# A change to a kernel

A Trainium2 kernel in raw Bass. Each change is traced through the code before it is run; then its result is given, and at the end why.

## The inputs

The reference program's inputs, by name, type and shape:

~~~text
L0_attn_x: float32 [4, 1024, 128]
L0_attn_in_proj_w: float32 [512, 128]
L0_attn_A_log: float32 [256, 16]
L0_attn_B_mat: float32 [256, 16]
L0_attn_C_mat: float32 [256, 16]
L0_attn_out_proj_w: float32 [128, 256]
L0_attn_ln_w: float32 [128]
L0_attn_ln_b: float32 [128]
L0_ffn_gate_w: float32 [128, 8]
L0_ffn_gate_b: float32 [8]
L0_ffn_w1: float32 [8, 128, 256]
L0_ffn_b1: float32 [8, 256]
L0_ffn_w2: float32 [8, 256, 128]
L0_ffn_b2: float32 [8, 128]
L1_attn_Wq: float32 [8, 128, 128]
L1_attn_Wk: float32 [8, 128, 128]
L1_attn_Wv: float32 [8, 128, 128]
L1_ffn_router_w: float32 [64, 128]
L1_ffn_correction_bias: float32 [64]
L1_ffn_up_w: float32 [64, 128, 64]
L1_ffn_down_w: float32 [64, 64, 128]
L1_ffn_shared_up_w: float32 [128, 256]
L1_ffn_shared_down_w: float32 [256, 128]
L2_attn_in_proj_w: float32 [512, 128]
L2_attn_conv_w: float32 [256, 1, 4]
L2_attn_conv_b: float32 [256]
L2_attn_x_proj_w: float32 [33, 256]
L2_attn_A_log: float32 [16]
L2_attn_D: float32 [256]
L2_attn_out_proj_w: float32 [128, 256]
L2_ffn_router_w: float32 [8, 128]
L2_ffn_W1: float32 [8, 128, 512]
L2_ffn_b1: float32 [8, 512]
L2_ffn_W2: float32 [8, 512, 128]
L2_ffn_b2: float32 [8, 128]
L3_attn_W_qkvb: float32 [3088, 128]
L3_attn_W_o: float32 [128, 1024]
L3_attn_ln_g: float32 [128]
L3_attn_ln_b: float32 [128]
L3_ffn_gate_w: float32 [128, 8]
L3_ffn_experts: float32 [8, 128, 128]
~~~

## The kernel

This version passes the check below. Parts that the changes do not touch are left out, as marked.

~~~python
import concourse.bass as bass
from concourse import mybir
from contextlib import ExitStack
F32 = mybir.dt.float32
BF16 = mybir.dt.bfloat16
U32 = mybir.dt.uint32
ALU = mybir.AluOpType
ACT = mybir.ActivationFunctionType
AX = mybir.AxisListType
P = 128
BATCH, SEQ, C = 4, 1024, 128
T = BATCH * SEQ
# ... lines 13 to 20 left out
    def __init__(self, eng, sem, base=0):
        self.eng, self.sem, self.base, self.n = eng, sem, base, 0
    def link(self, ins):
        self.n += 1
        ins.then_inc(self.sem, 1)
        self.eng.wait_ge(self.sem, self.base + self.n)
def bcast(ap, n):
    return ap.unsqueeze(len(ap.shape)).to_broadcast(list(ap.shape) + [n])
# ... lines 29 to 41 left out
    def sem(self, name):
        self.sems.append(self.nc.alloc_semaphore(f"{self.name}_{name}"))
        return self.sems[-1]
# ... lines 45 to 100 left out
def mixer_and_top2(nc, X, XN, XT, ident, x_dram, in_proj_w, A_log, B_mat, C_mat, out_proj_w, ln_w, ln_b, gate_w, gate_b, w1, b1, w2, b2):
# ... lines 102 to 106 left out
    E, H = w1.shape[0], w1.shape[2]
    HT = H // P
    NH = E * HT
    TPB = SEQ // P
    GPB = SEQ // GROUP
    HB, RB, CB = 5, 3, 6
# ... lines 113 to 133 left out
    with Stage(nc, "mix") as s:
# ... lines 135 to 138 left out
        decay = s.sb("decay", [P, 1])
# ... lines 140 to 146 left out
        S = s.sb("S", [P, NSEG, ROW])
# ... lines 148 to 175 left out
        cb = s.sb("cb", [P, CB, GROUP])
# ... lines 177 to 196 left out
        with nc.Block() as block:
# ... lines 198 to 352 left out
            def _(act):
                def take_inputs(b, k):
                    if b:
                        act.wait_ge(scanned, b)
                    for half in range(2):
                        n = 8 * b + 2 * k + half
                        act.wait_ge(pj_mm, n + 1)
                        nc.scalar.activation(xs[:, k, half * GROUP:(half + 1) * GROUP], pj[n % 2][:], ACT.Copy).then_inc(pj_used, 1)
# ... lines 361 to 366 left out
                def deviation_in(b):
                    act.wait_ge(ivar_ready, b + 1)
                    nc.scalar.activation(idev[:], ivar[:], ACT.Sqrt, bias=eps2[:], scale=1.0 + LN_EPS).then_inc(istd_ready, 1)
# ... lines 370 to 372 left out
                def take_norm(b, g):
                    act.wait_ge(tr_mm, tr_use["norm", b, g] + 1)
                    nc.scalar.activation(XT[:, (b * GPB + g) * GROUP:(b * GPB + g + 1) * GROUP], tr[:], ACT.Identity,
                                         bias=aff[:, 1:2], scale=aff[:, 0:1]).then_inc(tr_free, 1)
                def take_turned(b, g):
                    act.wait_ge(tr_mm, tr_use["in", b, g] + 1)
                    nc.scalar.activation(XT[:, (b * GPB + g) * GROUP:(b * GPB + g + 1) * GROUP], tr[:], ACT.Copy).then_inc(tr_free, 1)
                def exponentials(b):
                    act.wait_ge(shifted, b + 1)
                    nc.scalar.activation(ex[:], lg[:], ACT.Exp).then_inc(ex_ready, 1)
                def take_weights(b):
# ... lines 384 to 386 left out
                    for g in range(GPB):
                        act.wait_ge(wt_mm, GPB * b + g + 1)
                        nc.scalar.activation(wT[:, b % 2, g * GROUP:(g + 1) * GROUP], po[g][0:E, :], ACT.Copy).then_inc(wt_copied, 1)
# ... lines 390 to 395 left out
                def take_out(n):
# ... lines 397 to 399 left out
                    nc.scalar.activation(oT[:, n % 2], acc[:], ACT.Copy).then_inc(o_copied, 1)
                def spread_out(n):
                    act.wait_ge(tr_mm, tr_use["out", n] + 1)
                    nc.scalar.activation(XN[:, n * TPG:(n + 1) * TPG].rearrange("p t c -> p (t c)"), tr[:], ACT.Copy).then_inc(tr_free, 1)
# ... lines 404 to 436 left out
                nc.scalar.activation(wiT[:], pj[0][:], ACT.Copy).then_inc(w_copied, 1)
                nc.scalar.activation(woT[:].rearrange("p k c -> p (k c)"), pj[1][:, 0:CT * P], ACT.Copy).then_inc(w_copied, 1)
                act.wait_ge(w_copied, 2)
                act.wait_ge(c_in, 48)
                nc.scalar.activation(al[:], al[:], ACT.Exp).then_inc(exp_ready, 1)
# ... lines 442 to 466 left out
            def _(pool):
                def weigh(J):
# ... lines 469 to 474 left out
                    nc.gpsimd.tensor_tensor(h[:, J % HB], r[:, J % RB], cb[:, n % CB], ALU.mult).then_inc(h_ready, 1)
# ... lines 476 to 497 left out
            def _(dve):
                c = Chain(dve, ch)
                tt, ts, stt, redu = nc.vector.tensor_tensor, nc.vector.tensor_scalar, nc.vector.scalar_tensor_tensor, nc.vector.tensor_reduce
                def correct(b, k, d, many):
# ... lines 502 to 512 left out
                    L = limS[:].rearrange("p k d -> p (k d)")[:, bass.ds(n, 1)]
# ... lines 514 to 520 left out
                    stt(gk, q[:, lead:steps, 1], w, gk, ALU.mult, ALU.add).then_inc(fix[b], 1)
# ... lines 522 to 537 left out
                def take_masks(b):
# ... lines 539 to 545 left out
                    stt(one[:], count[:], 1.0, bit[:], ALU.is_equal, ALU.mult).then_inc(ch, 1)
                    stt(many[:], count[:], 1.5, bit[:], ALU.is_gt, ALU.mult).then_inc(ch, 1)
# ... lines 548 to 555 left out
                def statistics_in(b):
# ... lines 557 to 566 left out
                    stt(ivar[:], ivar[:], 1.0 / C, idev[:], ALU.mult, ALU.add).then_inc(ivar_ready, 1)
# ... lines 568 to 599 left out
                def add_mixed(b):
# ... lines 601 to 614 left out
                    stt(var[:], var[:], 1.0 / C, dev[:], ALU.mult, ALU.add).then_inc(var_ready, 1)
# ... lines 616 to 621 left out
                def route(b):
# ... lines 623 to 625 left out
                    tt(lg[:], lg[:], red[:].to_broadcast([P, TPB, E]), ALU.subtract).then_inc(shifted, 1)
# ... lines 627 to 631 left out
                    stt(lg[:], rank[:], 1.5, ex[:], ALU.is_lt, ALU.mult).then_inc(w_ready, 1)
# ... lines 633 to 689 left out
def relu_attention(nc, X, XN, XT, ident, Wq, Wk, Wv):
# ... lines 691 to 697 left out
    with Stage(nc, "attn") as s:
# ... lines 699 to 721 left out
        with nc.Block() as block:
# ... lines 723 to 804 left out
            def _(act):
                norm.root(act)
                act.wait_ge(w_mm, 1)
                nc.scalar.activation(wvT[:, 0:4].rearrange("p h c -> p (h c)"), sc[2][:], ACT.Copy).then_inc(w_copied, 1)
                nc.scalar.activation(wvT[:, 4:8].rearrange("p h c -> p (h c)"), sc[3][:], ACT.Copy).then_inc(w_copied, 1)
                for g in range(NG):
                    norm.take(act, g)
                with act.Fori(0, BATCH) as b:
                    with act.Fori(0, H // 2) as h2:
                        for par in range(2):
# ... lines 815 to 817 left out
                            nc.scalar.activation(q[:, par, GROUP:], qp[1][:], ACT.Copy).then_inc(q_act, 1)
                            act.wait_ge(v_mm, hh * 2 + 2)
                            nc.scalar.activation(v[:, par, TPG:].rearrange("p k c -> p (k c)"), sc[3][:], ACT.Copy).then_inc(v_act, 1)
                            for k, blk in enumerate(BLOCKS):
                                if not blk[4]:
                                    act.wait_ge(s_mm, hh * NB + (k + 1))
                                    nc.scalar.activation(sim[:, par, k], sc[k % SC][:], ACT.Relu, scale=1.0 / SEQ).then_inc(sim_act, 1)
                    act.wait_ge(sums_done, b + 1)
                    nc.scalar.activation(o[:, GROUP:], op[1][:], ACT.Copy).then_inc(o_act, 1)
# ... lines 827 to 855 left out
def moe_grouped(nc, X, XN, XT, ident, router_w, bias, up_w, down_w, shared_up, shared_down):
    E, I = router_w.shape[0], up_w.shape[2]
# ... lines 858 to 865 left out
    HB, RB, CB = 6, 4, 8
# ... lines 867 to 871 left out
    with Stage(nc, "grp") as s:
# ... lines 873 to 885 left out
        cb = s.sb("cb", [P, CB, GROUP])
# ... lines 887 to 892 left out
        rw_in, bias_in, w_in, made, rwT_mm, rwT_ready, logits_mm, sg_ready, c_ready, ct_mm, ct_ready = (s.sem(n) for n in (
            "rw_in", "bias_in", "w_in", "made", "rwT_mm", "rwT_ready", "logits_mm", "sg_ready", "c_ready", "ct_mm", "ct_ready"))
# ... lines 895 to 899 left out
        with nc.Block() as block:
            @block.sync
            def _(sp):
# ... lines 903 to 906 left out
                sp.dma_start(bs[:], bias.rearrange("(a e) -> a e", a=1).to_broadcast([P, E])).then_inc(bias_in, 16)
# ... lines 908 to 912 left out
                for g in range(NG):
                    sp.wait_ge(ct_out[g], 16)
                    for j in range(NR):
# ... lines 916 to 920 left out
                        for a in range(EPT):
                            src = cT_dram[EPT * j + a:EPT * j + a + 1, g * GROUP:(g + 1) * GROUP].to_broadcast([I, GROUP])
                            sp.dma_start(cb[a * I:(a + 1) * I, n % CB], src).then_inc(cb_in[n % CB], 16)
# ... lines 924 to 988 left out
            def _(act):
                def take_weights(g):
# ... lines 991 to 993 left out
                    nc.scalar.activation(cT[:, g % 2], lx[g % 2][0:E, :], ACT.Copy).then_inc(ct_ready, 1)
# ... lines 995 to 1004 left out
                def take_out(g):
# ... lines 1006 to 1008 left out
                    nc.scalar.activation(oT[:, g % 2], po[g % 2][:], ACT.Copy).then_inc(o_copied, 1)
                act.wait_ge(rwT_mm, 1)
                nc.scalar.activation(rwT[:], tr[0][:, 0:E], ACT.Copy).then_inc(rwT_ready, 1)
# ... lines 1012 to 1033 left out
            def _(dve):
                c = Chain(dve, ch)
                tt, ts, stt, red = nc.vector.tensor_tensor, nc.vector.tensor_scalar, nc.vector.scalar_tensor_tensor, nc.vector.tensor_reduce
# ... lines 1037 to 1040 left out
                def rank_step(a, b):
                    for q in range(a, b):
                        other = m1[:, :, q:q + 1]
                        if q:
                            c.link(tt(tmp[:, :, :q], other.to_broadcast([P, TPG, q]), m1[:, :, :q], ALU.is_gt))
                            c.link(tt(rank[:, :, :q], rank[:, :, :q], tmp[:, :, :q], ALU.add))
                        if q < G - 1:
                            c.link(tt(tmp[:, :, q + 1:], other.to_broadcast([P, TPG, G - 1 - q]), m1[:, :, q + 1:], ALU.is_ge))
                            c.link(tt(rank[:, :, q + 1:], rank[:, :, q + 1:], tmp[:, :, q + 1:], ALU.add))
                def route_step(g, k):
                    sg_ = sg[:, g * TPG:(g + 1) * TPG]
                    thr = top[:, :, K - 1:K].to_broadcast([P, TPG, E])
                    if k == 0:
                        dve.wait_ge(sg_ready, g + 1)
                        c.link(tt(sfc[:], sg_, bs[:].unsqueeze(1).to_broadcast([P, TPG, E]), ALU.add))
                        c.link(red(flat(m1), grp(sfc), AX.X, ALU.max))
                    elif k == 1:
                        c.link(tt(grp(eq), grp(sfc), bcast(flat(m1), EG), ALU.is_equal))
                        c.link(red(flat(cnt), grp(eq), AX.X, ALU.add))
                    elif k == 2:
                        c.link(stt(flat(v2), flat(eq), -BIG, flat(sfc), ALU.mult, ALU.add))
# ... lines 1062 to 1070 left out
                    elif k == 8:
                        c.link(ts(rank[:], rank[:], TOPG - 0.5, None, ALU.is_lt))
                        c.link(tt(grp(v2), grp(sfc), bcast(flat(rank), EG), ALU.mult))
# ... lines 1074 to 1086 left out
                    elif k == 11:
                        c.link(tt(v2[:], v2[:], one[:].to_broadcast([P, TPG, E]), ALU.add))
                        c.link(stt(flat(v2), flat(v2), K + 0.5, flat(eq), ALU.is_lt, ALU.mult))
# ... lines 1090 to 1094 left out
                    elif k == 13:
                        c.link(nc.vector.reciprocal(one[:], one[:]))
                        c.link(tt(gt[:], gt[:], one[:].to_broadcast([P, TPG, E]), ALU.mult))
                        c.link(ts(gt[:], gt[:], 2.5, None, ALU.mult))
                        dve.sem_inc(c_ready, 1)
                def weigh(J):
# ... lines 1101 to 1103 left out
                    if j < NR:
# ... lines 1105 to 1107 left out
                        tt(h[:, J % HB], sq[:, J % RB], cb[:, n % CB], ALU.mult).then_inc(h_done, 1)
# ... lines 1109 to 1128 left out
def selective_scan(nc, X, XN, XT, ident, in_proj_w, conv_w, conv_b, x_proj_w, A_log, D, out_proj_w):
    DI, TAPS = conv_w.shape[0], conv_w.shape[2]
    CT = DI // P
    N = A_log.shape[0]
    PAD = TAPS - 1
    L = 64
    TPB = SEQ // P
    HALF = P // L
# ... lines 1137 to 1142 left out
    with Stage(nc, "ssm") as s:
# ... lines 1144 to 1153 left out
        negA = s.sb("negA", [P, N])
        negArow = s.sb("negArow", [P, 1])
        le = s.sb("le", [P, P])
        after = s.sb("after", [P, P])
        ones = s.sb("ones", [P, P])
        halves = s.sb("halves", [P, TPB, HALF])
        steps = s.sb("steps", [P, 8])
        low1 = s.sb("low1", [P, 1])
        low2 = s.sb("low2", [P, 1])
        own = s.sb("own", [P, CPG, L])
        selC = s.sb("selC", [P, N, P], BF16)
        selR = s.sb("selR", [P, HALF, P], BF16)
# ... lines 1166 to 1171 left out
        Bt = s.sb("Bt", [P, 2, TPB, N])
        VV = s.sb("VV", [P, TPB, P])
        dsb = s.sb("dsb", [P, GROUP])
        wa = s.sb("wa", [P, TPB, N])
        W2 = s.sb("W2", [P, TPB, HALF, N])
# ... lines 1177 to 1183 left out
        b1 = s.sb("b1", [P, GROUP], BF16)
        q1 = s.sb("q1", [P, GROUP])
        C3 = s.sb("C3", [P, 2, GROUP], BF16)
        E = s.sb("E", [P, 2, GROUP])
# ... lines 1188 to 1192 left out
        sm = s.ps("sm")
        tp = [s.ps(f"tp{k}") for k in range(2)]
        acc = s.ps("acc")
        cb = [s.ps(f"cb{k}") for k in range(2)]
        w_in, c_in, w_mm, w_copied, wx_ready, made, padded, negA_ready = (s.sem(n) for n in (
            "w_in", "c_in", "w_mm", "w_copied", "wx_ready", "made", "padded", "negA_ready"))
# ... lines 1199 to 1206 stand in the diff
            "E_ready", "EB_ready", "bc_mm", "G_ready", "sum_mm", "Mt_ready", "y_mm", "y_ready", "out_mm", "x_added", "vector_chain", "scalar_chain"))
        yt_half, Hg_ready = s.sem("yt_half"), s.sem("Hg_ready")
        norm = Norm(nc, s, X, XN, XT, ident, tp)
        def by_parity(ap):
            return ap.rearrange("p (i h t) -> p h i t", h=HALF, t=L)
        with nc.Block() as block:
            @block.sync
            def _(sp):
# ... lines 1215 to 1220 left out
                sp.dma_start(negA[:], A_log.rearrange("(a n) -> a n", a=1).to_broadcast([P, N])).then_inc(c_in, 16)
# ... lines 1222 to 1224 left out
            def _(pool):
# ... lines 1226 to 1229 left out
                nc.gpsimd.memset(halves[:], 1.0).then_inc(made, 1)
# ... lines 1231 to 1233 left out
                nc.gpsimd.memset(selC[:], 0.0).then_inc(made, 1)
# ... lines 1235 to 1240 left out
                keep(halves[:, :, 0], [[0, TPB]], L - 1, -1)
                keep(halves[:, :, 1], [[0, TPB]], -L, 1)
# ... lines 1243 to 1248 left out
                nc.gpsimd.memset(halves[:, TPB - 1, 1:2], 0.0).then_inc(made, 1)
                for part in range(3):
                    pool.wait_ge(made, 19 + 4 * part)
                    for h in range(HALF):
                        base = -(h * 4 * N + part * N)
                        nc.gpsimd.affine_select(out=selC[:, :, h * L:(h + 1) * L], in_=selC[:, :, h * L:(h + 1) * L], compare_op=ALU.not_equal, fill=1.0,
# ... lines 1255 to 1257 left out
                def front(b):
                    pool.wait_ge(delta_ready, b + 1)
                    if b:
                        pool.wait_ge(inc_mm, 2 * b)
                    nc.gpsimd.tensor_tensor(VV[:], le[:].unsqueeze(1).to_broadcast([P, TPB, P]), bcast(delta[:, b % 2], P), ALU.mult).then_inc(VV_ready, 1)
                    for g in range(2):
                        pool.wait_ge(ed_done, 2 * b + g + 1)
                        nc.gpsimd.tensor_tensor(ed[:, g], ed[:, g], own[:].rearrange("p c t -> p (c t)"), ALU.mult).then_inc(own_done, 1)
                def states(b):
                    for n in range(N):
                        k = b * N + n
                        pool.wait_ge(E_ready, k + 1)
                        if k >= 2:
                            pool.wait_ge(G_ready, k - 1)
                        nc.gpsimd.tensor_tensor(EB[:, n % 2].rearrange("p (i t) -> p i t", t=L), E[:, n % 2].rearrange("p (i t) -> p i t", t=L),
                                                bcast(Bt[:, b % 2, :, n], L), ALU.mult).then_inc(EB_ready, 1)
                pool.wait_ge(B_ready, 1)
# ... lines 1275 to 1280 left out
            def _(pe):
# ... lines 1282 to 1293 left out
                def project(b, n):
                    k, half = divmod(n, 2)
                    m = b * 8 + n
                    if m >= 2:
                        pe.wait_ge(pj_copied, m - 1)
                    if b >= 2 and n == 4:
# ... lines 1300 to 1305 stand in the diff
                    if b:
                        pe.wait_ge(row_mm, 2 * b)
                        pe.wait_ge(cd_ready, 2 * b)
                    for i in range(TPB):
                        for k in range(CT):
                            ins = nc.tensor.matmul(sm[:, i * ROW:(i + 1) * ROW], xc[:, b, k, i * P:(i + 1) * P], wxT[:, k], start=(k == 0), stop=(k == CT - 1))
                    ins.then_inc(raw_mm, 1)
                    if b >= 2:
                        pe.wait_ge(y_ready, CT * (b - 1))
                    for h in range(HALF):
                        for k in range(CT):
                            ins = nc.tensor.matmul(tp[0][h * L:(h + 1) * L, :].rearrange("p (i t) -> p i t", t=L), wxC[:, k], by_parity(xc[:, b, k])[:, h],
                                                   start=(k == 0), stop=(k == CT - 1))
                    ins.then_inc(C_mm, 1)
# ... lines 1320 to 1326 stand in the diff
                            for k in range(CT):
                                ins = nc.tensor.transpose(tp[(u + 1) % 2][:, (i * CT + k) * P:(i * CT + k + 1) * P],
                                                          xc[:, b, k, (2 * u + i) * P:(2 * u + i + 1) * P], ident[:])
                        ins.then_inc(x_mm, 1)
                    if b == 0:
                        pe.wait_ge(made, 18)
                    pe.wait_ge(delta_ready, b + 1)
                    pe.wait_ge(B_ready, b + 1)
                    nc.tensor.matmul(sm[:, TPB * ROW:TPB * ROW + TPB], after[:], delta[:, par], start=True, stop=True).then_inc(suf_mm, 1)
                    pe.wait_ge(VV_ready, b + 1)
                    pe.wait_ge(x_copied, 8 * (b + 1) - 2)
                    for h in range(HALF):
                        ins = nc.tensor.matmul(tp[1][:], after[:], VV[:, :, h * L:(h + 1) * L], start=(h == 0), stop=(h == HALF - 1))
                    ins.then_inc(diff_mm, 1)
                    pe.wait_ge(x_copied, 8 * (b + 1))
                    nc.tensor.matmul(tp[0][:], ones[:], VV[:, 0:4].rearrange("p i t -> p (i t)"), start=True, stop=True).then_inc(inc_mm, 1)
                    pe.wait_ge(wa_done, b + 1)
                    pe.wait_ge(B_ready, b + 1)
                    nc.tensor.matmul(sm[:], ones[:], VV[:, 4:8].rearrange("p i t -> p (i t)"), start=True, stop=True).then_inc(inc_mm, 1)
                    pe.wait_ge(W2_ready, b + 1)
                    pe.wait_ge(diff_copied, b + 1)
                    for k in range(CT):
                        rows = tp[1][:, k * N * CPB:(k + 1) * N * CPB].rearrange("p (n c) -> p c n", c=CPB)
                        for i in range(TPB):
                            w = xtok[:, par, i, k * P:(k + 1) * P]
                            if i < TPB - 1:
                                ins = nc.tensor.matmul(rows[:, 2 * i + 1:2 * i + 3], w, W2[:, i], start=True, stop=True)
                            else:
                                nc.tensor.matmul(rows[:, CPB - 1:CPB], w, W2[:, i, 0:1], start=True, stop=True)
                                ins = nc.tensor.matmul(rows[:, 0:1], w, W2[:, i, 1:2], start=True, stop=True)
                    ins.then_inc(S_mm, 1)
                    pe.wait_ge(ed_done, 2 * b + 2)
                    pe.wait_ge(pa_done, 2 * b + 2)
                    for g in range(2):
                        m = 2 * b + g
                        pe.wait_ge(C_ready, b + 1)
                        for h in range(HALF):
# ... lines 1364 to 1369 stand in the diff
                    pe.wait_ge(Hg_ready, CT * (b + 1))
                    for g in range(2):
                        for k in range(CT):
                            ins = nc.tensor.transpose(tp[1][:, (g * CT + k) * P:(g * CT + k + 1) * P], Hg[:, g, k].rearrange("p c n -> p (c n)"), ident[:])
                    ins.then_inc(h_mm, 1)
                def turned_states(b, k, g):
# ... lines 1376 to 1383 left out
                    o = tp[g]
# ... lines 1385 to 1400 left out
                def beside(b, n):
                    if b + 2 < BATCH and n in IN_AT:
                        project(b + 2, IN_AT.index(n))
                    if b >= 0 and n in TURN_AT:
                        turned_states(b, *divmod(TURN_AT.index(n), 2))
                    if b >= 0:
# ... lines 1407 to 1428 stand in the diff
                front(0)
                for b in range(BATCH):
                    states(b)
                    if b + 1 < BATCH:
                        front(b + 1)
                for k in range(CT):
# ... lines 1435 to 1439 left out
            def _(act):
                norm.root(act)
                act.wait_ge(c_in, 16 * (4 + P // N))
                nc.scalar.activation(negA[:], negA[:], ACT.Exp).then_inc(ach, 1)
                nc.scalar.activation(negArow[:], negArow[:], ACT.Exp).then_inc(ach, 1)
                act.wait_ge(w_mm, 1)
                nc.scalar.activation(wiT[:], pj[0][:], ACT.Copy).then_inc(w_copied, 1)
                nc.scalar.activation(woT[:].rearrange("p k c -> p (k c)"), pj[1][:, 0:CT * P], ACT.Copy).then_inc(w_copied, 1)
                nc.scalar.activation(wxT[:], sm[:, 0:CT * P].rearrange("p (k c) -> p k c", c=P)[:, :, 0:ROW], ACT.Copy).then_inc(w_copied, 1)
# ... lines 1449 to 1451 left out
                def take_x(b, n):
# ... lines 1453 to 1456 left out
                    nc.scalar.activation(xin[:, b % 2, k, PAD + half * GROUP:PAD + (half + 1) * GROUP], pj[n % 2][:], ACT.Copy).then_inc(pj_copied, 1)
# ... lines 1458 to 1460 left out
                        act.wait_ge(pj_mm, b * 8 + n + 1)
                        if b >= 2:
                            act.wait_ge(y_ready, CT * (b - 1))
                        nc.scalar.activation(z[:, b % 2, k - CT, half * GROUP:(half + 1) * GROUP], pj[n % 2][:], ACT.Silu).then_inc(pj_copied, 1)
                def take_conv(b):
# ... lines 1466 to 1471 stand in the diff
                    act.wait_ge(raw_mm, b + 1)
                    if b:
                        act.wait_ge(delta_ready, b)
                    nc.scalar.activation(e1[:], raw[:, :, 0], ACT.Abs).then_inc(abs_done, 1)
                    act.wait_ge(abs_done, b + 1)
                    nc.scalar.activation(e1[:], e1[:], ACT.Exp, scale=-1.0).then_inc(exp_done, 1)
                    act.wait_ge(exp_done, b + 1)
                    nc.scalar.activation(e1[:], e1[:], ACT.Ln, bias=1.0).then_inc(ln_done, 1)
                    act.wait_ge(delta_ready, b + 1)
                    if b >= 2:
                        act.wait_ge(y_mm, 4 * (b - 1))
                    for u in range(4):
                        act.wait_ge(x_mm, 4 * b + u + 1)
# ... lines 1485 to 1496 stand in the diff
                    for g in range(2):
                        act.wait_ge(inc_mm, 2 * b + g + 1)
                        act.wait_ge(pa_done, 2 * b + g + 1)
                        nc.scalar.activation(ed[:, g], (tp[0] if g == 0 else sm)[:], ACT.Exp, scale=negArow[:]).then_inc(ed_done, 1)
                    act.wait_ge(pa_done, 2 * b + 2)
# ... lines 1502 to 1518 stand in the diff
                for n in range(4):
                    take_x(0, n)
                take_z(0)
                take_conv(0)
                front(0)
# ... lines 1524 to 1529 left out
            def _(dve):
                c = Chain(dve, ch)
                tt, ts, stt = nc.vector.tensor_tensor, nc.vector.tensor_scalar, nc.vector.scalar_tensor_tensor
                norm.vector(dve)
                dve.wait_ge(ach, 2)
                ts(negA[:], negA[:], -1.0, None, ALU.mult).then_inc(negA_ready, 1)
# ... lines 1536 to 1538 left out
                nc.vector.tensor_copy(wxC[:, :, 0:3 * N].rearrange("p k (a n) -> p k a n", a=3),
                                      wxT[:, :, 1 + N:].unsqueeze(2).to_broadcast([P, CT, 3, N])).then_inc(wx_ready, 2)
                dve.wait_ge(made, 15)
                c.link(tt(low1[:], steps[:, 4:5], steps[:, 1:2], ALU.subtract))
                c.link(tt(low1[:], low1[:], steps[:, 5:6], ALU.subtract))
# ... lines 1544 to 1546 left out
                def conv(b, step):
# ... lines 1548 to 1553 left out
                        return
                    ins = stt(o, xin[:, par, k, j:j + SEQ], cw[:, k, j:j + 1], o, ALU.mult, ALU.add)
                    if j < TAPS - 1:
                        c.link(ins)
                    else:
                        ins.then_inc(conv_done, 1)
# ... lines 1560 to 1578 stand in the diff
                        dve.wait_ge(inc_mm, 2 * b + g + 1)
# ... lines 1580 to 1589 stand in the diff
                        nc.vector.tensor_tensor_scan(H[:, k].rearrange("p n c -> p (n c)"), Pd[:].rearrange("p n c -> p (n c)"),
                                                     tp[1][:, k * N * CPB:(k + 1) * N * CPB], 0.0, ALU.mult, ALU.add).then_inc(H_ready, 1)
                    if b:
                        dve.wait_ge(h_mm, b)
                    for k in range(CT):
                        dve.wait_ge(H_ready, CT * b + k + 1)
                        nc.vector.tensor_copy(Hg[:, :, k].rearrange("p g c n -> p g n c"), H[:, k].rearrange("p n (g c) -> p g n c", g=2)).then_inc(Hg_ready, 1)
                    for g in range(2):
                        dve.wait_ge(row_mm, 2 * b + g + 1)
                        dve.wait_ge(own_done, 2 * b + g + 1)
                        tt(cd[:, par, g], (sm if g == 0 else tp[0])[:], ed[:, g], ALU.mult).then_inc(cd_ready, 1)
                def states(b):
                    for n in range(N):
                        k = b * N + n
                        dve.wait_ge(EB_ready, k + 1)
                        dve.wait_ge(bc_mm, k + 1)
                        if k >= 2:
                            dve.wait_ge(sum_mm, k - 1)
                        tt(G[:, n % 2], cb[n % 2][:], EB[:, n % 2], ALU.mult).then_inc(G_ready, 1)
                        beside(b - 1, n)
                def mask(b):
# ... lines 1611 to 1613 left out
                    tt(Mt[:].rearrange("p i (h t) -> p i h t", h=HALF), acc[:].rearrange("p (i t) -> p i t", t=L).unsqueeze(2).to_broadcast([P, TPB, HALF, L]),
                       le[:].rearrange("p (h t) -> p h t", h=HALF).unsqueeze(1).to_broadcast([P, TPB, HALF, L]), ALU.mult).then_inc(Mt_ready, 1)
                def skip(b, k, g):
# ... lines 1617 to 1619 left out
                    stt(yt[:, k, at], xc[:, b, k, at], Ds[:, k:k + 1], tp[g][:], ALU.mult, ALU.add).then_inc(yt_half, 1)
# ... lines 1621 to 1651 left out
def capacity_route(nc, X, XN, XT, ident, router_w, idx, capacity, prefetch):
    E = router_w.shape[0]
    with Stage(nc, "route") as s:
# ... lines 1655 to 1660 left out
        before = s.sb("before", [P, P])
# ... lines 1662 to 1666 left out
        rw_in, made, rwT_mm, rwT_ready, logits_mm, shifted, exp_ready, prob_ready, pb_mm, pb_ready = (s.sem(n) for n in (
            "rw_in", "made", "rwT_mm", "rwT_ready", "logits_mm", "shifted", "exp_ready", "prob_ready", "pb_mm", "pb_ready"))
# ... lines 1669 to 1671 left out
        with nc.Block() as block:
# ... lines 1673 to 1686 left out
            def _(pe):
# ... lines 1688 to 1701 left out
                for i in range(NT):
# ... lines 1703 to 1705 left out
                    nc.tensor.transpose(bank[2 + g % 2][:, k * P:(k + 1) * P], prob[:, i].to_broadcast([P, P]), ident[:]).then_inc(pb_mm, 1)
# ... lines 1707 to 1718 left out
            def _(act):
                act.wait_ge(rwT_mm, 1)
                nc.scalar.activation(rwT[:], bank[0][:, 0:E], ACT.Copy).then_inc(rwT_ready, 1)
# ... lines 1722 to 1725 left out
                nc.scalar.activation(ex[:], lg[:], ACT.Exp).then_inc(exp_ready, 1)
                for g in range(NG):
                    act.wait_ge(pb_mm, TPG * (g + 1))
                    nc.scalar.activation(pb[:, g * GROUP:(g + 1) * GROUP], bank[2 + g % 2][:], ACT.Copy).then_inc(pb_ready, 1)
                act.wait_ge(cnt_mm, NT)
                for k in range(NG):
                    nc.scalar.activation(cnt[:, k * GROUP:(k + 1) * GROUP], bank[k][0:E, :], ACT.Copy).then_inc(cnt_ready, 1)
                act.wait_ge(cnt_ready, NG)
            @block.vector
            def _(dve):
                c = Chain(dve, ch)
                tt, ts, stt, redu = nc.vector.tensor_tensor, nc.vector.tensor_scalar, nc.vector.scalar_tensor_tensor, nc.vector.tensor_reduce
# ... lines 1738 to 1741 left out
                tt(lg[:], lg[:], red[:].to_broadcast([P, NT, E]), ALU.subtract).then_inc(shifted, 1)
# ... lines 1743 to 1751 left out
                for i in range(NT):
# ... lines 1753 to 1759 left out
                    stt(ahead[:, i % 2, a:b], pb[:, a:b], p_i, before[:], ALU.subtract, ALU.is_lt).then_inc(ahead_ready, 1)
# ... lines 1761 to 1765 left out
                c.link(tt(tmp[:], hot[:], first[:].unsqueeze(1).to_broadcast([P, NT, E]), ALU.mult))
# ... lines 1767 to 1778 left out
def moe_capacity(nc, X, XN, XT, ident, idx, ys_dram, load_next, router_w, W1, b1, W2, b2):
    E, F = W1.shape[0], W1.shape[2]
# ... lines 1781 to 1789 left out
    with Stage(nc, "cap") as s:
        w1 = s.sb("w1", [P, E, F])
        w2 = s.sb("w2", [P, E * KT, C])
        b1s = s.sb("b1", [P, E * KT])
# ... lines 1794 to 1796 left out
        def prefetch(sp):
            sp.dma_start(w1[:], W1.rearrange("e c f -> c e f")).then_inc(w_in, 16)
            sp.dma_start(b1s[:], b1.rearrange("e (k p) -> p (e k)", p=P)).then_inc(w_in, 16)
            sp.dma_start(w2[:], W2.rearrange("e (k p) c -> p (e k) c", p=P)).then_inc(w_in, 16)
# ... lines 1801 to 1810 left out
        with Stage(nc, "experts") as s1:
# ... lines 1812 to 1817 left out
            sent, x_mm, xT_copied, up_mm, relu_done, dn_mm, yT_ready, bk_mm, yo_ready = (s1.sem(n) for n in (
                "sent", "x_mm", "xT_copied", "up_mm", "relu_done", "dn_mm", "yT_ready", "bk_mm", "yo_ready"))
# ... lines 1820 to 1822 left out
            with nc.Block() as block:
# ... lines 1824 to 1829 left out
                def _(sp):
                    def load(e):
                        if e >= 3:
                            sp.wait_ge(x_mm, 2 * (e - 2))
# ... lines 1834 to 1852 left out
                def _(pe):
                    def turn_in(U):
# ... lines 1855 to 1861 left out
                        ins.then_inc(x_mm, 1)
# ... lines 1863 to 1917 left out
                def _(dve):
                    def take_in(U):
                        e, a, n = UNITS[U]
                        dve.wait_ge(x_mm, U - ND + 1)
# ... lines 1922 to 1938 left out
def delta_rule(nc, X, XN, XT, ident, idx, ys_dram, routed_experts, W_qkvb, W_o, ln_g, ln_b, next_gate_w, gates):
    S = BATCH
    D_ = 64
    NH = W_o.shape[1] // D_
    JT = SEQ // P
# ... lines 1944 to 1962 left out
    with Stage(nc, "delta") as s:
# ... lines 1964 to 1971 left out
        with Stage(nc, "wload") as s1:
# ... lines 1973 to 1992 left out
            with nc.Block() as block:
# ... lines 1994 to 2033 left out
                def _(act):
# ... lines 2035 to 2038 left out
                    def take(g):
                        act.wait_ge(t_mm, g + 1)
                        nc.scalar.activation(XT[:, g * GROUP:(g + 1) * GROUP], turned[g % 2][:], ACT.Copy).then_inc(xt_ready, 1)
                    def weights(part):
                        for half in range(2):
                            if part == 2:
                                nc.scalar.activation(wv[:, half * GROUP:(half + 1) * GROUP], pw[part * 2 + half][:], ACT.Copy).then_inc(w_copied, 1)
                                continue
                            src = pw[part * 2 + half][:].rearrange("p (a h d) -> p a h d", h=2, d=D_)
                            for sh in range(SHIFTS):
                                dst = wE[:, part, half * 4:(half + 1) * 4, sh].rearrange("p a (h d) -> p a h d", h=2)
                                if sh:
                                    nc.scalar.activation(dst[..., D_ - sh:], src[..., 0:sh], ACT.Copy, scale=-1.0)
                                last = nc.scalar.activation(dst[..., 0:D_ - sh], src[..., sh:], ACT.Copy)
# ... lines 2053 to 2071 left out
                def _(dve):
                    c = Chain(dve, ch)
                    tt, ts, stt = nc.vector.tensor_tensor, nc.vector.tensor_scalar, nc.vector.scalar_tensor_tensor
                    def statistics(g):
# ... lines 2076 to 2088 left out
                        stt(dev[:, own], dev[:, own], 0.25, dev[:, own], ALU.mult, ALU.mult).then_inc(ch, 1)
                        c.n += 2
                        dve.wait_ge(ch, c.n)
                        stt(var[:, own], var[:, own], 1.0 / C, dev[:, own], ALU.mult, ALU.add).then_inc(var_ready, 1)
# ... lines 2093 to 2107 left out
        with Stage(nc, "dots") as s1:
# ... lines 2109 to 2148 left out
            with nc.Block() as block:
# ... lines 2150 to 2196 left out
                def _(act):
# ... lines 2198 to 2220 left out
                    def sums_out(par):
# ... lines 2222 to 2224 left out
                        for k in range(3):
                            nc.scalar.activation(ev[:, k], sums[k][:], ACT.Copy).then_inc(ev_ready, 1)
# ... lines 2227 to 2246 left out
                def _(dve):
                    tt, stt = nc.vector.tensor_tensor, nc.vector.scalar_tensor_tensor
# ... lines 2249 to 2384 left out
        with Stage(nc, "out") as s1:
# ... lines 2386 to 2394 left out
            total, away, spread, dev, rstd, shift = (s1.sb(n, [P, JT, S]) for n in ("total", "away", "spread", "dev", "rstd", "shift"))
# ... lines 2396 to 2409 left out
            with nc.Block() as block:
                @block.sync
                def _(sp):
                    for k, a in enumerate((ln_g, ln_b)):
                        sp.dma_start(gb[:, k], a.rearrange("(a c) -> a c", a=1).to_broadcast([P, C])).then_inc(v_in, 16)
# ... lines 2415 to 2476 left out
                def _(act):
# ... lines 2478 to 2481 left out
                    def squares_of(j):
                        act.wait_ge(summed, S * (j + 1))
                        nc.scalar.activation(away[:, j], total[:, j], ACT.Copy, scale=-1.0 / C).then_inc(away_ready, 1)
                        act.wait_ge(away_ready, j + 1)
                        for t in range(S):
                            nc.scalar.activation(seen[:, t], XN[:, t * JT + j], ACT.Square, bias=away[:, j, t:t + 1], accum_out=spread[:, j, t:t + 1]).then_inc(squared, 1)
                    def deviation(j0, j1, n):
# ... lines 2489 to 2493 left out
                        nc.scalar.activation(dev[:, j0:j1], spread[:, j0:j1], ACT.Sqrt, bias=eps[:], scale=1.0 / C).then_inc(dev_ready, 1)
                    def deviation2(pair):
                        act.wait_ge(spread2_ready, pair + 1)
                        nc.scalar.activation(dev2[:, 2 * pair:2 * pair + 2], spread2[:, 2 * pair:2 * pair + 2], ACT.Sqrt, bias=eps[:], scale=1.0 / C).then_inc(dev2_ready, 1)
# ... lines 2498 to 2558 left out
                def _(dve):
# ... lines 2560 to 2566 left out
                    ts, stt = nc.vector.tensor_scalar, nc.vector.scalar_tensor_tensor
# ... lines 2568 to 2650 left out
def sinkhorn_gates(nc, ident, v, coef):
    E = v.shape[2]
    TPB = SEQ // P
# ... lines 2654 to 2658 left out
    with Stage(nc, "sink") as s:
# ... lines 2660 to 2678 left out
        made, v_ready, sums_mm, vt_mm, left_ready, spot_ready, chosen_mm, hit_ready = (s.sem(n) for n in (
            "made", "v_ready", "sums_mm", "vt_mm", "left_ready", "spot_ready", "chosen_mm", "hit_ready"))
        rank_mm, best_ready, consts, vp_ready, ch = (s.sem(n) for n in ("rank_mm", "best_ready", "consts", "vp_ready", "vector_chain"))
        with nc.Block() as block:
# ... lines 2683 to 2714 left out
            def _(dve):
                c = Chain(dve, ch)
                tt, ts, stt, redu = nc.vector.tensor_tensor, nc.vector.tensor_scalar, nc.vector.scalar_tensor_tensor, nc.vector.tensor_reduce
# ... lines 2718 to 2763 left out
    E = experts.shape[0]
# ... lines 2765 to 2842 left out
        made = s.sem("made")
# ... lines 2844 to 2885 left out
~~~

## The check

Each version is built for the chip and then run in the instruction-level simulator with its race detector on. The run must end, and the outputs must be finite and agree with the reference within bounds. A version can fail by a data race, a semaphore race, a deadlock, NaN or inf, wrong values, a read of memory that it has not written, or a refusal by the build. The simulator fills memory that was never written with NaN and refuses most reads of bytes that still belong to an earlier tile.

## Change 1, to the kernel above

~~~diff
--- before.py
+++ after.py
@@ -1199,8 +1199,8 @@
         pj_mm, pj_copied, conv_done, xc_ready = (s.sem(n) for n in ("pj_mm", "pj_copied", "conv_done", "xc_ready"))
         raw_mm, abs_done, exp_done, ln_done, B_ready, delta_ready, VV_ready = (s.sem(n) for n in (
             "raw_mm", "abs_done", "exp_done", "ln_done", "B_ready", "delta_ready", "VV_ready"))
-        C_mm, C_ready, x_mm, x_copied, suf_mm, diff_mm, diff_copied, inc_mm, ed_done, pa_done, wa_done = (s.sem(n) for n in (
-            "C_mm", "C_ready", "x_mm", "x_copied", "suf_mm", "diff_mm", "diff_copied", "inc_mm", "ed_done", "pa_done", "wa_done"))
+        C_mm, C_read, C_ready, x_mm, x_copied, suf_mm, diff_mm, diff_copied, inc_mm, ed_done, pa_done, wa_done = (s.sem(n) for n in (
+            "C_mm", "C_read", "C_ready", "x_mm", "x_copied", "suf_mm", "diff_mm", "diff_copied", "inc_mm", "ed_done", "pa_done", "wa_done"))
         Pd_ready, wa_exp, W2_ready, S_mm, H_ready, h_mm, h_copied, own_done, row_mm, cd_ready = (s.sem(n) for n in (
             "Pd_ready", "wa_exp", "W2_ready", "S_mm", "H_ready", "h_mm", "h_copied", "own_done", "row_mm", "cd_ready"))
         E_ready, EB_ready, bc_mm, G_ready, sum_mm, Mt_ready, y_mm, y_ready, out_mm, x_added, ch, ach = (s.sem(n) for n in (
@@ -1300,6 +1300,11 @@
                         pe.wait_ge(x_added, 2 * (b - 1))
                     at = b * SEQ + half * GROUP
                     nc.tensor.matmul(pj[n % 2][:], wiT[:, k * P:(k + 1) * P], XT[:, at:at + GROUP], start=True, stop=True).then_inc(pj_mm, 1)
+                def spread(b, n):
+                    k = b * N + n
+                    if k >= 2:
+                        pe.wait_ge(G_ready, k - 1)
+                    nc.tensor.matmul(cb[n % 2][:], selC[:, n], C3[:, b % 2], start=True, stop=True).then_inc(bc_mm, 1)
                 def front(b):
                     par = b % 2
                     pe.wait_ge(xc_ready, CT * (b + 1))
@@ -1320,7 +1325,7 @@
                     for u in range(4):
                         m = b * 4 + u
                         if u == 1:
-                            pe.wait_ge(C_ready, b + 1)
+                            pe.wait_ge(C_read, b + 1)
                         if u >= 2:
                             pe.wait_ge(x_copied, 2 * (m - 1))
                         for i in range(2):
@@ -1364,6 +1369,10 @@
                             ins = nc.tensor.matmul((sm if g == 0 else tp[0])[:].rearrange("p (i h t) -> p h i t", h=HALF, t=L)[:, h], selR[:, h],
                                                    C3[:, par, g * 4 * L:(g + 1) * 4 * L], start=True, stop=True)
                         ins.then_inc(row_mm, 1)
+                    if b == 0:
+                        pe.wait_ge(made, 31)
+                    spread(b, 0)
+                    spread(b, 1)
                     if b:
                         for n in range(4, 8):
                             project(b, n)
@@ -1407,22 +1416,13 @@
                         for pair in OUT_AT.get(n, ()):
                             output(b, pair)
                 def states(b):
-                    def spread(n):
-                        k = b * N + n
-                        if k >= 2:
-                            pe.wait_ge(G_ready, k - 1)
-                        nc.tensor.matmul(cb[n % 2][:], selC[:, n], C3[:, b % 2], start=True, stop=True).then_inc(bc_mm, 1)
                     if b:
                         pe.wait_ge(Mt_ready, b)
-                    else:
-                        pe.wait_ge(made, 31)
-                    spread(0)
-                    spread(1)
                     for n in range(N):
                         pe.wait_ge(G_ready, b * N + n + 1)
                         nc.tensor.matmul(acc[:], ident[:], G[:, n % 2], start=(n == 0), stop=(n == N - 1)).then_inc(sum_mm, 1)
                         if n + 2 < N:
-                            spread(n + 2)
+                            spread(b, n + 2)
                         beside(b - 1, n)
                 for n in range(8):
                     project(0, n)
@@ -1466,6 +1466,12 @@
                     for k in range(CT):
                         act.wait_ge(conv_done, CT * b + k + 1)
                         nc.scalar.activation(xc[:, b, k], xc[:, b, k], ACT.Silu, bias=cbias[:, k:k + 1]).then_inc(xc_ready, 1)
+                def decay(b, n):
+                    k = b * N + n
+                    if k >= 2:
+                        act.wait_ge(EB_ready, k - 1)
+                    act.wait_ge(diff_copied, b + 1)
+                    nc.scalar.activation(E[:, n % 2], dsb[:], ACT.Exp, scale=negA[:, n:n + 1]).then_inc(E_ready, 1)
                 def front(b):
                     par = b % 2
                     raw = sm[:, 0:TPB * ROW].rearrange("p (i r) -> p i r", r=ROW)
@@ -1485,12 +1491,12 @@
                         for i in range(2):
                             nc.scalar.activation(xtok[:, par, 2 * u + i], tp[(u + 1) % 2][:, i * DI:(i + 1) * DI], ACT.Copy,
                                                  scale=delta[:, par, 2 * u + i:2 * u + i + 1]).then_inc(x_copied, 1)
-                    act.wait_ge(diff_mm, b + 1)
-                    nc.scalar.activation(dsb[:], tp[1][:], ACT.Copy).then_inc(diff_copied, 1)
                     act.wait_ge(wa_done, b + 1)
                     if b:
                         act.wait_ge(W2_ready, b)
                     nc.scalar.activation(wa[:], wa[:], ACT.Exp).then_inc(wa_exp, 1)
+                    act.wait_ge(diff_mm, b + 1)
+                    nc.scalar.activation(dsb[:], tp[1][:], ACT.Copy).then_inc(diff_copied, 1)
                     if b:
                         act.wait_ge(cd_ready, 2 * b)
                         act.wait_ge(own_done, 2 * b)
@@ -1502,17 +1508,16 @@
                     if b:
                         act.wait_ge(H_ready, CT * b)
                     nc.scalar.activation(Pd[:, :, 1:], pa[:, :, 1:], ACT.Exp).then_inc(Pd_ready, 1)
+                    decay(b, 0)
+                    decay(b, 1)
                     if b:
                         take_z(b)
                     act.wait_ge(h_mm, b + 1)
                     nc.scalar.activation(hst[:, par].rearrange("p g k d -> p (g k d)"), tp[1][:], ACT.Copy).then_inc(h_copied, 1)
                 def states(b):
                     for n in range(N):
-                        k = b * N + n
-                        if k >= 2:
-                            act.wait_ge(EB_ready, k - 1)
-                        act.wait_ge(diff_copied, b + 1)
-                        nc.scalar.activation(E[:, n % 2], dsb[:], ACT.Exp, scale=negA[:, n:n + 1]).then_inc(E_ready, 1)
+                        if n >= 2:
+                            decay(b, n)
                         if b < BATCH - 1 and n in TAKE_AT:
                             take_x(b + 1, TAKE_AT.index(n))
                 act.wait_ge(negA_ready, 2)
@@ -1560,19 +1565,24 @@
                 def front(b):
                     par = b % 2
                     raw = sm[:, 0:TPB * ROW].rearrange("p (i r) -> p i r", r=ROW)
+                    dve.wait_ge(C_mm, b + 1)
+                    c.link(nc.vector.tensor_copy(b1[:], tp[0][:]))
+                    stt(q1[:], b1[:], low1[:], tp[0][:], ALU.mult, ALU.add).then_inc(C_read, 1)
                     dve.wait_ge(raw_mm, b + 1)
                     dve.wait_ge(ln_done, b + 1)
                     stt(delta[:, par], raw[:, :, 0], 0.0, e1[:], ALU.max, ALU.add).then_inc(delta_ready, 1)
                     nc.vector.tensor_copy(Bt[:, par], raw[:, :, 1:1 + N]).then_inc(B_ready, 1)
-                    dve.wait_ge(C_mm, b + 1)
-                    c.link(nc.vector.tensor_copy(b1[:], tp[0][:]))
-                    c.link(stt(q1[:], b1[:], low1[:], tp[0][:], ALU.mult, ALU.add))
+                    dve.wait_ge(C_read, b + 1)
                     c.link(nc.vector.tensor_copy(b1[:], q1[:]))
                     stt(C3[:, par], b1[:], low2[:], q1[:], ALU.mult, ALU.add).then_inc(C_ready, 1)
                     dve.wait_ge(suf_mm, b + 1)
                     if b:
                         dve.wait_ge(wa_exp, b)
                     tt(wa[:], negA[:].unsqueeze(1).to_broadcast([P, TPB, N]), bcast(sm[:, TPB * ROW:TPB * ROW + TPB], N), ALU.mult).then_inc(wa_done, 1)
+                    dve.wait_ge(wa_exp, b + 1)
+                    dve.wait_ge(B_ready, b + 1)
+                    c.link(tt(wa[:], wa[:], Bt[:, par], ALU.mult))
+                    tt(W2[:], wa[:].unsqueeze(2).to_broadcast([P, TPB, HALF, N]), bcast(halves[:], N), ALU.mult).then_inc(W2_ready, 1)
                     if b:
                         dve.wait_ge(Pd_ready, b)
                     for g in range(2):
@@ -1580,10 +1590,6 @@
                         c0, m = g * CPG, CPG - g
                         total = (tp[0] if g == 0 else sm)[:].rearrange("p (c t) -> p c t", t=L)[:, 0:m, L - 1]
                         tt(pa[:, :, c0 + 1:c0 + 1 + m], bcast(negA[:], m), total.unsqueeze(1).to_broadcast([P, N, m]), ALU.mult).then_inc(pa_done, 1)
-                    dve.wait_ge(wa_exp, b + 1)
-                    dve.wait_ge(B_ready, b + 1)
-                    c.link(tt(wa[:], wa[:], Bt[:, par], ALU.mult))
-                    tt(W2[:], wa[:].unsqueeze(2).to_broadcast([P, TPB, HALF, N]), bcast(halves[:], N), ALU.mult).then_inc(W2_ready, 1)
                     dve.wait_ge(S_mm, b + 1)
                     dve.wait_ge(Pd_ready, b + 1)
                     for k in range(CT):
~~~

### Trace

1. The hunks in order.
 - Semaphores: one new, `C_read`.
 - PE: `spread(b, n)` becomes a sibling function (banks `cb[0..1]`, buffers `selC`, `C3`).
 - PE `front`: the u == 1 wait becomes `C_read` (bank `tp[0]`).
 - PE `front`: the `made` 31 wait and `spread(b, 0)`, `spread(b, 1)` now follow `row_mm`.
 - PE `states`: loses those calls and keeps `Mt_ready`.
 - ACT: new `decay(b, n)` (`E`, `dsb`, `negA`).
 - ACT `front`: the exponential of `wa` moves ahead of the `dsb` copy, and `decay(b, 0)`, `decay(b, 1)` follow `Pd_ready`. `states` does n >= 2 only.
 - DVE `front`: the reads of `tp[0]` come first, and the `wa`/`W2` pair moves ahead of the `pa` loop (`halves`, `Bt`).

2. Does `C_read` release `tp[0]` too early? DVE runs `c.link(nc.vector.tensor_copy(b1[:], tp[0][:]))`, then the stt into `q1` with `.then_inc(C_read, 1)`. The stt is the last reader of `tp[0]`, and the copy before it was waited on through the chain. At b = 0, PE's u = 1 transposes wait for 1; at b = 3, for 4. The next write of `b1` and read of `q1` follow `dve.wait_ge(C_read, b + 1)`, which covers the read-after-write that the Trainium skill warns the DVE drain does not cover. The bank is safe.

3. Can DVE stall by taking C first? `C_mm` follows `raw_mm` on PE with no wait on this batch's DVE results; for b >= 2 it needs `y_ready` of CT * (b - 1), as before. ACT's Abs, Exp and Ln need only `raw_mm` and older counts. No cycle forms.

4. `b1` and `q1` across batches: front(b+1) overwrites `b1` after C3's stt read it. In front(b) DVE waits for `row_mm` 2b + 2, which PE gives only after `C_ready` b + 1, the increment of that stt. The overwrite is ordered.

5. Early spreads. PE's loop is front(0), states(0), front(1) and so on. For b = 1, with N states, k = N and the wait is `G_ready` N - 1, so `cb[0]`'s reader at k - 2 is done. PE already waited for `G_ready` N in states(0). For the second call k = N + 1, the wait is N, and `cb[1]` is free. `C3[:, par]` is covered by `C_ready` in the row loop. At b = 0 `made` 31 covers `selC`. The `Mt_ready` wait guards `acc`, whose first matmul still follows it. `bc_mm` counts in the same order. The spreads close.

6. `C3[:, par]` is rewritten two batches later. DVE's states(b) waited for `bc_mm` up to (b + 1) * N, so every spread of batch b has read it.

7. Early decays. decay(1, 0) waits for `EB_ready` N - 1, so Pool has read E slot 0 of k = N - 2. decay(1, 1) waits for N. Pool finishes states(0) before front(1), and ACT's `ed` in front(1) already depends on Pool-fed `inc_mm`. `dsb` is rewritten only after `diff_mm`, which needs `VV_ready` from Pool after its last `E_ready` wait of the earlier batch, so earlier decay reads are over. `negA_ready` 2 is waited on before ACT's main part.

8. Does the swap of `wa` and `dsb` deadlock? ACT waits for `wa_done`, which needs `suf_mm`; PE issues that before its `VV_ready` and `diff_mm`. DVE's new wait for `wa_exp` b + 1 needs only the x copies, `wa_done` and older counts (`W2_ready` b). Of a batch's two `inc_mm` increments the second needs `wa_done`, and neither needs this batch's `pa_done`. PE's S matmuls still wait for `diff_copied` before writing `tp[1]`. No cycle.

9. `W2` operands. `W2`'s last reader was PE in the earlier batch, and DVE waited for `S_mm` b. `wa` is ordered by `wa_exp`, and `Bt` by `B_ready`. That leaves `halves[:]`, which Pool writes during setup. What orders those writes before the first `W2` now?

10. Old path at b = 0: DVE waited for `inc_mm`, which needs `VV_ready`, which Pool gives in front(0) after its setup, including `pool.wait_ge(made, 19 + 4 * part)`. ACT's `wa` exponential also stood behind `diff_mm`, which needs `VV_ready` as well. Both links are gone from the way to `W2`.

11. New path: `W2` follows `wa_exp` 1, then `wa_done` 1, then `suf_mm` 1. Before `suf_mm`, PE has `if b == 0: pe.wait_ge(made, 18)`, `delta_ready` and `B_ready`. `delta_ready` and `B_ready` lead back to DVE, ACT and PE. DVE's own printed setup wait is `made` 15. So the printed path guarantees 18 of the increments.

12. Is `halves` complete at 18? Its writes are the memset to 1.0, two `keep` calls, and last `nc.gpsimd.memset(halves[:, TPB - 1, 1:2], 0.0).then_inc(made, 1)`, directly before the part loop. The loop waits for 19 at part 0, 23 and 27 after; three parts of 4 from 19 give 31, the final count waited on. So 19 increments precede the loop, and the last in program order is this memset. A wait for 18 can pass while it is outstanding.

13. Could something else order it? The x copies need `x_mm`, which needs `xc_ready` and `C_read`; none depends on Pool's `VV` in the printed lines. The setup lines for `padded` and DVE lines 1544 to 1546 are left out and may carry another Pool dependency, but no printed one reaches 19. In time the memset probably lands long before, so values would be right; but nothing orders the [P, 1] write on Pool with DVE's read of all `halves`. This suspicion stays open and becomes the finding.

14. Remaining: `pa` after `W2` still precedes ACT's `ed` through `pa_done`, and ACT's read of `tp[0]` for g = 0 runs against DVE's read of `sm` for g = 1, different banks. Row matmuls wait for both `ed_done` and `pa_done`.

15. Weighing: banks, spreads, decays and counts all hold. The moved `W2` loses its transitive dependence on Pool's setup, and the printed waits stop one increment short of the last write of `halves`. The forecast is a data race on `halves` at batch 0; an unprinted wait is the main way it could pass.

Verdict before the run: it fails with a data race (chance of passing: 27 in 100).

### Result

The version failed with a data race.

~~~text
RaceCondition: Single-core race (core 0)
READ(ssm_halves) without proper synchronization with prior op WRITE(ssm_halves) which is Pool instruction #214, but this READ is only synchronized with Pool instructions through #213.
Prior Instruction I-16301 :  PL Memset out=[dt.float32@ssm_halves_set+15:[[16, 128], [1, 1]]] mode=Const constant=0  update:S[ssm_made]++1
Current Instruction I-18061 : DVE TensorTensor wait:S[ssm_vector_chain]>=15 out=[dt.float32@ssm_W2_set:[[256, 128], [1, 256]]] in=[dt.float32@ssm_wa_set:[[128, 128], [16, 8], [0, 2], [1, 16]], dt.float32@ssm_halves_set:[[16, 128], [1, 16], [0, 16]]] op=AluOpType.mult  update:S[ssm_W2_ready]++1
~~~

## Trying a fix

Steps 11 and 12 found it: Pool instruction #214 is the `halves` memset, increment 19 of `made`; DVE's `W2` read is ordered only through #213, matching the wait for 18. The wait for `ssm_vector_chain` 15 covers DVE alone. DVE needs `made` 19 before the first `W2`.

~~~diff
--- before.py
+++ after.py
@@ -1580,4 +1580,6 @@
                         dve.wait_ge(wa_exp, b)
                     tt(wa[:], negA[:].unsqueeze(1).to_broadcast([P, TPB, N]), bcast(sm[:, TPB * ROW:TPB * ROW + TPB], N), ALU.mult).then_inc(wa_done, 1)
+                    if b == 0:
+                        dve.wait_ge(made, 19)
                     dve.wait_ge(wa_exp, b + 1)
                     dve.wait_ge(B_ready, b + 1)
~~~

Nineteen counts the memset itself, and Pool issues the later increments of `made` only after its own wait for 19, so the new wait has no semaphore race. Pool's printed setup needs nothing from DVE's `front`, so no cycle is expected. Later batches inherit the order from batch 0. The count rests on the wait `19 + 4 * part` being exact; a second fault in the early spreads or decays is the remaining risk, and it looks small. Chance of passing: 88 in 100.

The patched version passed the check.

The run confirms that `dve.wait_ge(made, 19)` at batch 0 orders the `W2` read after the memset, and the check found no second fault; the patched version was not run on a chip. The patch cures the fault and keeps every move of the change. It gives up only a possible overlap of the batch 0 product of `wa` and `Bt` with Pool's setup. By the code, PE's `pe.wait_ge(made, 18)` raised to 19 would also reach `W2`, through `suf_mm`.

## Why change 1 failed

The rule, from the message, is that a read must be synchronized with the last write to its bytes; the Trainium skill's overview likewise calls unsynced concurrent access to the same memory a real hazard. Before the change, `dve.wait_ge(inc_mm, 2 * b + g + 1)` stood ahead of the `W2` pair and led through `VV_ready` to Pool's `front(0)`, which stands after setup.

On a chip a late memset would leave 1.0 where 0.0 belongs and give a wrong `W2`; the ordering is truly absent, though the memset would probably land long before (not run).

The trace in hindsight. The forecast was right, and by the right cause. Steps 10 to 12 decided it, and they hold.

Step 7 says "Pool finishes states(0) before front(1), and ACT's `ed` in front(1) already depends on Pool-fed `inc_mm`". Its second half is printed: `ed` waits for `inc_mm`, which follows `VV_ready` on PE. Its first half, and the remark on `dsb` that rests on it, are not shown: Pool's main loop is left out (lines 1275 to 1280), and the printed `front(0)`, `states(b)`, `front(b + 1)` loop that follows the diff's `beside` and `states` is PE's. The patched version passed with the early decays in place, so the run found no fault there.

Step 13's open doubt, that an unprinted wait might reach 19, is settled by the failing run: none did. Steps 12 and 13 leaned on left-out setup lines for the order of the 19 increments; the message and the pass of the patched version, which waits for 19, bear it out.

To carry over. When a consumer is moved ahead of a wait, check every operand, constants written at setup included, for ordering that came only through that wait, and count whether the remaining semaphore thresholds reach the operand's last write.
